# Transformer layer with causal attention and a sine-modulated feed-forward network

A Trainium2 kernel in raw Bass, and a series of changes to it. Each change is traced through the code, then its result is given.

The kernel runs three phases that pass data through the DRAM tensors `qk_parts`, `v_parts` and `x1`: normalisation with the Q, K and V products, attention with the output projection, and a feed-forward network. Float32 operands are split into a high and a low part, V into three parts, and TensorE sums the products named in `PASSES`. In attention a slot schedule staggers scores, exponentials, high and low parts, weighing, turning and projection, with rings of `PR`, `HR` and `YR` slots. In the feed-forward phase a first block loads and splits the weights with `split_weights` and prepares small vectors, and a second block loops over 16 chunks of 512 rows. Counting semaphores raised by finished instructions and DMA loads order the engines against each other.

## The inputs

The reference program's inputs, by name, type and shape:

~~~text
L0_attn_h: float32 [8, 1024, 512]
L0_attn_Wqvk: float32 [512, 1536]
L0_attn_Wo: float32 [512, 512]
L0_ffn_W1: float32 [512, 2048]
L0_ffn_b1: float32 [2048]
L0_ffn_quantum_phases: float32 [2048]
L0_ffn_quantum_weights_real: float32 [2048]
L0_ffn_quantum_weights_imag: float32 [2048]
L0_ffn_W2: float32 [2048, 512]
L0_ffn_b2: float32 [512]
~~~

## The kernel

This version passes the check below. Parts that the changes do not touch are left out, as marked.

~~~python
import math
from contextlib import ExitStack
import concourse.bass as bass
from concourse import mybir
F32 = mybir.dt.float32
F32R = mybir.dt.float32r
BF16 = mybir.dt.bfloat16
F16 = mybir.dt.float16
ALU = mybir.AluOpType
ACT = mybir.ActivationFunctionType
AX_X = mybir.AxisListType.X
P = 128
BATCH, SEQ, D = 8, 1024, 512
HEADS, HD = 16, 32
FF = 2048
CH = 512
TPC = CH // P
KT = D // P
CPB = SEQ // CH
NCH = BATCH * CPB
HPG = P // HD
GROUPS = HEADS // HPG
EPS = 1e-5
VP = 3
VF = HD + 1
VH = VP * VF
VROW = HEADS * VH
START = 1
MASKED = -1e30
PASSES = ((0, 0), (0, 1), (1, 0))
def split_weights(block, loads, raw, sem_loaded, sem_hi, sem_lo, after_loads=None, last_scalar=None,
                  first_vector=None):
    R = len(raw)
    @block.sync
    def _(sp):
        for n, (src, _at) in enumerate(loads):
            if n >= R:
                sp.wait_ge(sem_lo, n - R + 1)
            sp.dma_start(raw[n % R], src).then_inc(sem_loaded[n % R], 16)
        if after_loads:
            after_loads(sp)
    @block.scalar
    def _(act):
        for n, (_src, at) in enumerate(loads):
            act.wait_ge(sem_loaded[n % R], 16 * (n // R + 1))
            act.activation(at(0), raw[n % R], ACT.Copy).then_inc(sem_hi, 1)
        if last_scalar:
            last_scalar(act)
    @block.vector
    def _(dve):
        if first_vector:
            first_vector(dve)
        for n, (_src, at) in enumerate(loads):
            dve.wait_ge(sem_hi, n + 1)
            dve.tensor_tensor(at(1), raw[n % R], at(0).bitcast(F32), ALU.subtract).then_inc(sem_lo, 1)
def identity_matrix(pool, tile, sem):
    pool.memset(tile, 0.0).then_inc(sem, 1)
    pool.wait_ge(sem, 1)
    pool.affine_select(out=tile, in_=tile, compare_op=ALU.not_equal, fill=1.0, base=0,
                       pattern=[[-1, P]], channel_multiplier=1).then_inc(sem, 1)
def qkv_phase(nc, x, w_qvk, qk_parts, v_parts):
    MM = 12
    QK = 8
    BANKS = 6
    STAGE = 4
    SCHED = [("mm", m) for m in range(6)] + [("tr", 0), ("mm", 6), ("tr", 1), ("mm", 7), ("tr", 2), ("mm", 8),
                                             ("tr", 3), ("mm", 9), ("mm", 10), ("mm", 11)]
    ctx = ExitStack()
    with ctx:
        def sb(name, shape, dt=F32):
            return ctx.enter_context(nc.sbuf_tensor(name, shape, dt))
        def sem(name):
            return ctx.enter_context(nc.semaphore("q_" + name))
        w = sb("q_w", [P, 2, KT, 3 * D], F32R)
        raw = sb("q_raw", [P, KT, 3 * D])
        xin = sb("q_x", [P, 2, TPC, D])
        xT = sb("q_xT", [P, 2, 2, KT, CH], F32R)
# ... lines 78 to 89 left out
        pt = ctx.enter_context(nc.psum_tensor("q_pt", [P, 2, CH], F32))
        pm = ctx.enter_context(nc.psum_tensor("q_pm", [P, BANKS, CH], F32))
# ... lines 92 to 104 left out
            def first_chunks(sp):
                for e in range(2):
                    sp.dma_start(xin[:, e], x_v[e]).then_inc(x_loaded[e], 16)
# ... lines 108 to 111 left out
            def _(pool):
                identity_matrix(pool, ident[:, :], ident_set)
                pool.memset(half[:, :], -0.5).then_inc(half_set, 1)
                pool.memset(eps[:, :], EPS).then_inc(half_set, 1)
                pool.memset(zeros[:, :, :], 0.0).then_inc(half_set, 1)
                pool.memset(vstage[:, :, :, 0, HD:VF], 1.0).then_inc(half_set, 1)
                pool.memset(vstage[:, :, :, 1:VP, HD:VF], 0.0).then_inc(half_set, 1)
        with nc.Block() as block:
            @block.sync
            def _(sp):
                def load(n, e):
                    sp.dma_start(xin[:, e], x_v[n]).then_inc(x_loaded[e], 16)
                def store(i, e):
                    n = 2 * i + e
                    for m in range(QK):
                        sp.wait_ge(qk_lo, QK * n + m + 1 + QK)
                        sp.dma_start(qk_parts[i, m].rearrange("l p t -> p l t")[:, :, e * CH:(e + 1) * CH],
                                     stage[:, m % STAGE].bitcast(F32)).then_inc(stored[m % STAGE], 16)
                    sp.wait_ge(v_out, TPC * n + TPC + TPC)
                    sp.dma_start(v_parts[i].rearrange("(c t p) f -> c p t f", p=P, t=TPC)[e],
                                 vstage[:, :, :, :, :].rearrange("p t h a f -> p t (h a f)")).then_inc(v_stored, 16)
                for s in (*stored, v_stored):
                    sp.sem_inc(s, START)
                with sp.Fori(0, BATCH - 1) as i:
                    for e in range(2):
                        sp.wait_ge(tr_done, KT * (2 * i + e) + KT)
                        load(2 * i + e + 2, e)
                        store(i, e)
                for e in range(2):
                    store(BATCH - 1, e)
                for s in stored:
                    sp.wait_ge(s, 16 * (QK // STAGE) * NCH + START)
                sp.wait_ge(v_stored, 16 * NCH + START)
            @block.gpsimd
            def _(pool):
                def rstd_of(n, e):
                    pool.wait_ge(mv_done, n + 1)
                    pool.tensor_tensor(ve[:, e], mv[:, e, :, 1], eps[:, :], ALU.add).then_inc(ve_done, 1)
                    pool.wait_ge(ve_done, n + 1)
                    pool.tensor_tensor(rstd[:, e], ve[:, e], half[:, :], ALU.pow).then_inc(rstd_done, 1)
                def v_low_parts(n):
                    for t in range(TPC):
                        m = TPC * n + t
                        pool.wait_ge(v_rest, m + 1 + TPC)
                        pool.tensor_tensor(vstage[:, t, :, 1, 0:HD], vrest[:, t % 2], zeros[:, :, :], ALU.add
                                           ).then_inc(v_second, 1)
                        pool.wait_ge(v_second, m + 1)
                        pool.tensor_tensor(vstage[:, t, :, 2, 0:HD], vrest[:, t % 2], vstage[:, t, :, 1, 0:HD],
                                           ALU.subtract).then_inc(v_out, 1)
                rstd_of(0, 0)
                with pool.Fori(0, BATCH - 1) as i:
                    for e in range(2):
                        rstd_of(2 * i + e + 1, 1 - e)
                        v_low_parts(2 * i + e)
                rstd_of(NCH - 1, 1)
                for n in (NCH - 2, NCH - 1):
                    v_low_parts(n)
# ... lines 169 to 222 left out
            def _(act):
                act.sem_inc(v_out, TPC)
                def transposed_hi(n, e, k):
                    act.wait_ge(tr_done, KT * n + k + 1)
                    act.activation(xT[:, e, 0, k, :], pt[:, k % 2, :], ACT.Copy).then_inc(tr_hi, 1)
                def chunk(i, e, last):
                    n = 2 * i + e
                    for kind, m in SCHED:
                        if kind == "tr":
                            if not last:
                                transposed_hi(n + 1, 1 - e, m)
                            continue
                        act.wait_ge(mm_done, MM * n + m + 1)
                        if m < QK:
                            act.wait_ge(stored[m % STAGE], 16 * (2 * n + m // STAGE) + START)
                            act.activation(stage[:, m % STAGE, 0], pm[:, m % BANKS, :], ACT.Copy).then_inc(qk_hi, 1)
                        else:
                            if m == QK:
                                act.wait_ge(v_stored, 16 * n + START)
                            act.activation(vstage[:, m - QK, :, 0, 0:HD],
                                           pm[:, m % BANKS, :].rearrange("p (h f) -> p h f", f=HD), ACT.Copy
                                           ).then_inc(v_first, 1)
                for k in range(KT):
                    transposed_hi(0, 0, k)
                with act.Fori(0, BATCH - 1) as i:
                    for e in range(2):
                        chunk(i, e, False)
                for e in range(2):
                    chunk(BATCH - 1, e, e == 1)
            @block.tensor
            def _(pe):
# ... lines 254 to 261 left out
                def output(n, e, m):
# ... lines 263 to 265 left out
                    elif before + MM < QK:
                        pe.wait_ge(qk_lo, QK * n + before + MM + 1)
                    else:
                        pe.wait_ge(v_rest, TPC * n + before + MM - QK + 1)
                    if m == 0:
                        pe.wait_ge(tr_lo, KT * n + KT)
                    terms = [(k, a, b) for k in range(KT) for a, b in PASSES]
                    for j, (k, a, b) in enumerate(terms):
                        if m < QK:
                            col = m * P if m < GROUPS else 2 * D + (m - GROUPS) * P
                            lhs, rhs = w[:, a, k, col:col + P], xT[:, e, b, k, :]
                        else:
                            lhs, rhs = xT[:, e, b, k, (m - QK) * P:(m - QK + 1) * P], w[:, a, k, D:2 * D]
                        last = pe.matmul(pm[:, m % BANKS, :], lhs, rhs, start=(j == 0), stop=(j == len(terms) - 1))
                    last.then_inc(mm_done, 1)
                def chunk(i, e, last):
                    n = 2 * i + e
                    for kind, m in SCHED:
                        if kind == "mm":
                            output(n, e, m)
                        elif not last:
                            transposes(n + 1, 1 - e, m)
                for k in range(KT):
# ... lines 289 to 292 left out
                for e in range(2):
                    chunk(BATCH - 1, e, e == 1)
QT = SEQ // P
QC = 256
TQ = QC // P
NC = SEQ // QC
STEPS = [(c, j) for c in range(NC) for j in range(TQ * (c + 1))]
NS = len(STEPS)
LAST_OF_C = [max(k for k, (c, _j) in enumerate(STEPS) if c == cc) for cc in range(NC)]
UNITS = GROUPS
def score_pieces():
    out = []
    for i in range(QT):
        for half in range(i // TPC + 1):
            n = min((i + 1) * P - half * CH, CH)
            per = CH // n
            out += [(i, half, list(range(h, h + per)), n) for h in range(0, HPG, per)]
    return out
LAG = 6
TURN_AT = [k + LAG + 2 for k in LAST_OF_C]
PIECES = score_pieces()
PIECES_AT = dict(enumerate((3, 3, 3, 2, 2, 2, 1, 2, 2, 3, 2, 2, 2, 2, 2, 3, 2)))
MAX_AT = 17
V_FREE_AT = LAG + 1
Q_FREE_AT = LAST_OF_C[CH // QC - 1] + 1
K_FREE_AT = max(k for k, (_c, j) in enumerate(STEPS) if j < TPC) + 1
WO_AT = list(range(10, 10 + 4 * QT, 2))
WO_AT_LAST = [10, 11, 12, 13, 14, 15, 16, 17, 19, 20, 21, 22, 28, 29, 30, 31]
DH = D // 2
WO_SMALL, WO_NORM, WO_ADD, WO_STORE = 1, 2, 3, 4
TAIL = WO_AT_LAST[-1] + WO_STORE + 1 - NS
assert sum(PIECES_AT.values()) == len(PIECES)
FIRST_OF_SECOND = next(m for m, (i, _half, _heads, _n) in enumerate(PIECES) if i >= TPC)
class Stage:
    def __init__(self, before, this, after):
        self.before, self.this, self.after = before, this, after
        self.wo_at = (WO_AT if after else WO_AT_LAST, WO_AT if this else WO_AT_LAST)
        self.slots = [(u, k) for u in range(UNITS if this else 1) for k in range(NS if this else TAIL)]
        self.work = self.shared_work()
    def earlier(self, u, k, lag):
        s = u * NS + k - lag
        if s < 0:
            return (s // NS, s % NS) if self.before else None
        return (s // NS, s % NS) if self.this else None
    def tiles(self, u, k, lag):
        return [(b, m // 2) for b, m in self.halves(u, k, lag) if m % 2]
    def halves(self, u, k, lag):
        s = u * NS + k - lag
        for m, (this, before) in enumerate(zip(*self.wo_at)):
            if s == this + (UNITS - 1) * NS and self.this:
                yield 0, m
            if s == before - NS and self.before:
                yield -1, m
    def shared_work(self):
        out = []
        for u, k in self.slots:
            if self.this and (u < UNITS - 1 or self.after):
                n = sum(PIECES_AT.get(kk, 0) for kk in range(k))
                out += [(u, k, "piece", u + 1, m) for m in range(n, n + PIECES_AT.get(k, 0))]
                if k == MAX_AT:
                    out.append((u, k, "max", u + 1, 0))
            for c, at in enumerate(TURN_AT):
                e = self.earlier(u, k, at)
                if e and e[1] == 0:
                    out.append((u, k, "turn", e[0], c))
            out += [(u, k, "wo", b, m) for b, m in self.halves(u, k, 0)]
        return out
    def at(self, u, k):
        return [(n, what, unit, m) for n, (uu, kk, what, unit, m) in enumerate(self.work) if (uu, kk) == (u, k)]
FIRST, MIDDLE, LAST, DRAIN = Stage(False, True, True), Stage(True, True, True), Stage(True, True, False), \
    Stage(True, False, False)
AHEAD = [("piece", m) for m in range(len(PIECES))] + [("max", 0)]
# ... lines 365 to 372 left out
def wait(engine, sem, count):
    if not (isinstance(count, int) and count <= 0):
        engine.wait_ge(sem, count)
def attention_phase(nc, x, w_o, qk_parts, v_parts, x1):
    SCALE = 1.0 / math.sqrt(D)
    KQ = 3 * HD
    KM = KQ + 2
    PR, HR, YR = 5, 10, 4
    LIFT = 8 * math.log(2)
    ctx = ExitStack()
    with ctx:
        def sb(name, shape, dt=F32):
            return ctx.enter_context(nc.sbuf_tensor("a_" + name, shape, dt))
        def ps(name, shape):
            return ctx.enter_context(nc.psum_tensor("a_" + name, shape, F32))
        def sem(name):
            return ctx.enter_context(nc.semaphore("a_" + name))
# ... lines 390 to 444 left out
        def load_x(sp, i, t):
            sp.dma_start(xr[:, t % 2, :], x_v[i, t]).then_inc(xr_loaded[t % 2], 16)
# ... lines 447 to 460 left out
            def _(pool):
                identity_matrix(pool, ident[:, :], const)
                pool.memset(identb[:, :], 0.0).then_inc(const, 1)
                pool.memset(mask_q[:, :], 0.0).then_inc(const, 1)
                pool.memset(mask_k[:, :], 0.0).then_inc(const, 1)
                pool.wait_ge(const, 5)
                pool.affine_select(out=identb[:, :], in_=identb[:, :], compare_op=ALU.not_equal, fill=1.0, base=0,
                                   pattern=[[-1, P]], channel_multiplier=1)
                pool.affine_select(out=mask_q[:, :], in_=mask_q[:, :], compare_op=ALU.is_ge, fill=MASKED, base=0,
                                   pattern=[[-1, P]], channel_multiplier=1)
                pool.affine_select(out=mask_k[:, :], in_=mask_k[:, :], compare_op=ALU.is_ge, fill=MASKED, base=0,
                                   pattern=[[1, P]], channel_multiplier=-1)
                pool.memset(half[:, :], -0.5)
                pool.memset(eps[:, :], EPS)
                pool.memset(minus[:, :], -1.0)
                pool.memset(lift[:, :], LIFT).then_inc(const, 1)
                for b in range(2):
                    pool.wait_ge(const, 6 + b)
                    pool.memset(kp[b][KQ:KM, :, :].bitcast(F32), 1.0).then_inc(const, 1)
        with nc.Block() as block:
# ... lines 481 to 490 left out
            def _(sp):
# ... lines 492 to 496 left out
                def run(i, stage):
                    for u, k in stage.slots:
                        v = UNITS * i + u
                        if k == 0 and stage.this and (u < UNITS - 1 or stage.after) and not (stage is FIRST and u == 0):
                            sp.wait_ge(st_done, NS * v)
                            load_qk(sp, i, u + 1, 1, True)
                            load_qk(sp, i, u + 1, 1, False)
                        if k == V_FREE_AT and stage.this and (u < UNITS - 1 or stage.after) and \
                                not (stage is FIRST and u == 0):
                            sp.wait_ge(pv_done, NS * v)
                            load_v(sp, i, u + 1)
                        if k == Q_FREE_AT and stage.this and (u < UNITS - 2 or stage.after):
                            sp.wait_ge(st_done, NS * v + Q_FREE_AT)
                            load_qk(sp, i, u + 2, 0, True)
                        if k == K_FREE_AT and stage.this and (u < UNITS - 2 or stage.after):
                            sp.wait_ge(st_done, NS * v + K_FREE_AT)
                            load_qk(sp, i, u + 2, 0, False)
                        for b, t in stage.tiles(u, k, WO_STORE):
                            sp.wait_ge(y_done, QT * (i + b) + t + 1)
                            sp.dma_start(x1_v[i + b + 2, t], y[:, t % YR, :]).then_inc(y_stored[t % YR], 16)
                            if t + 2 < QT:
# ... lines 518 to 528 left out
                for s in y_stored:
                    sp.wait_ge(s, 16 * BATCH * QT // YR)
            @block.tensor
            def _(pe):
# ... lines 533 to 542 left out
                def shared(i, at, before, what, unit, m, stage):
# ... lines 544 to 550 left out
                    elif what == "max":
                        pe.wait_ge(max_ready, UNITS * i + unit + 1)
                        last = pe.transpose(pw[0:HPG * QT, bank, 0:P], mx[:, :, :].rearrange("p h i -> p (h i)"),
                                            ident[:, :])
                    elif what == "turn":
                        pe.wait_ge(o_done, NC * (UNITS * i + unit) + m + 1)
                        for t in range(TQ):
                            last = pe.transpose(pw[:, bank, t * P:(t + 1) * P], o[:, m % 2, t, :], ident[:, :])
# ... lines 559 to 569 left out
                def scores(i, u, k, heads):
                    c, j = STEPS[k]
                    b, slot, v = u % 2, k % 2, UNITS * i + u
                    if heads[0] == 0:
                        if k == 0:
                            pe.wait_ge(nm_stored, 32 * v + 32)
                        wait(pe, exp_done, NS * v + k - 1)
                    for h in heads:
                        diagonal = j >= TQ * c
# ... lines 579 to 586 left out
                def weigh(i, u, k, t):
# ... lines 588 to 592 left out
                    if t == first:
                        pe.wait_ge(lo_done, NS * v + k + 1)
                        if k == 0:
                            pe.wait_ge(v_loaded[b], 16 * (2 * i + u // 2 + 1))
# ... lines 597 to 607 left out
                PARTS = 2 + TQ
# ... lines 609 to 624 left out
            def _(act):
                def exponentials(i, u, k):
                    v, off = UNITS * i + u, first_query(k)
                    wait(act, lo_done, NS * v + k - PR + 1)
                    act.wait_ge(st_done, NS * v + k + 1)
                    act.activation(prob[:, k % PR, :, off:QC], pst[:, k % 2, :, off:QC], ACT.Exp, scale=SCALE,
                                   bias=lift[:, :]).then_inc(exp_done, 1)
                def high(i, u, k):
                    v, off = UNITS * i + u, first_query(k)
                    act.wait_ge(exp_done, NS * v + k + 1)
                    wait(act, pv_done, NS * v + k - HR + 1)
                    act.activation(prob_hi[:, k % HR, :, off:QC], prob[:, k % PR, :, off:QC], ACT.Copy
                                   ).then_inc(hi_done, 1)
                def wo_norm(i, t):
                    act.wait_ge(small_done, 4 * (QT * i + t) + 4)
                    act.activation(y[:, t % YR, :], y[:, t % YR, :], ACT.Identity, bias=small[:, t % YR, 3:4],
                                   scale=small[:, t % YR, 1:2]).then_inc(y_norm, 1)
                def run(i, stage):
                    for u, k in stage.slots:
                        if stage.this:
                            exponentials(i, u, k)
                        e = stage.earlier(u, k, 1)
                        if e:
                            high(i, *e)
                        for b, t in stage.tiles(u, k, WO_NORM):
                            wo_norm(i + b, t)
                run_all(act, run)
            @block.vector
            def _(dve):
                def maxima(i, at, before, what, unit, m, bank):
# ... lines 655 to 664 left out
                    else:
                        v = UNITS * i + unit
                        wait(dve, nm_stored, 32 * v)
                        src = pw[0:HPG * QT, bank, 0:P]
                        dve.tensor_scalar(nm[:, 0, :], src, -1.0, None, ALU.mult).then_inc(nm_hi, 1)
                        dve.wait_ge(nm_hi, v + 1)
                        dve.scalar_tensor_tensor(nm[:, 1, :], src, -1.0, nm[:, 0, :].bitcast(F32), ALU.mult,
                                                 ALU.subtract).then_inc(released, 1)
                def sums(i, u, c, t):
                    dve.wait_ge(pv_done, NS * (UNITS * i + u) + STEPS.index((c, TQ * c + t)) + 1)
                    if t == 0:
                        wait(dve, o_done, NC * (UNITS * i + u) + c)
                    dve.tensor_reduce(osum[:, t], acc[:, t, 0:HPG * VH].rearrange("p (h a f) -> p h f a", a=VP, f=VF),
                                      AX_X, ALU.add).then_inc(acc_read, 1)
# ... lines 679 to 686 left out
                def turned(i, u, c, at, before, bank):
                    cols = slice(c * QC, (c + 1) * QC)
                    dve.wait_ge(work_done, before + at + 1)
                    dve.tensor_copy(oT[:, 0, u % UNITS, cols], pw[:, bank, 0:QC]).then_inc(oT_hi, 1)
                    dve.wait_ge(oT_hi, NC * (UNITS * i + u) + c + 1)
                    dve.tensor_tensor(oT[:, 1, u % UNITS, cols], pw[:, bank, 0:QC],
                                      oT[:, 0, u % UNITS, cols].bitcast(F32), ALU.subtract).then_inc(released, 1)
                def wo_stats(i, m, at, before, bank):
                    t, part = m // 2, m % 2
# ... lines 696 to 698 left out
                    if part == 0:
                        wait(dve, y_stored[s], 16 * (QT // YR * i + t // YR))
                    dve.tensor_copy(y[:, s, part * DH:(part + 1) * DH], pw[:, bank, 0:DH]).then_inc(released, 1)
                    if part == 1:
# ... lines 703 to 729 left out
            def _(pool):
                def low(i, u, k):
                    v, off = UNITS * i + u, first_query(k)
                    pool.wait_ge(hi_done, NS * v + k + 1)
                    pool.tensor_tensor(prob_lo[:, k % HR, :, off:QC], prob[:, k % PR, :, off:QC],
                                       prob_hi[:, k % HR, :, off:QC], ALU.subtract).then_inc(lo_done, 1)
# ... lines 736 to 748 left out
                def wo_add(i, t):
                    n, s = QT * i + t, t % YR
                    pool.wait_ge(y_norm, n + 1)
                    pool.wait_ge(xr_loaded[t % 2], 16 * (QT // 2 * i + t // 2 + 1))
                    pool.tensor_tensor(y[:, s, :], y[:, s, :], xr[:, t % 2, :], ALU.add).then_inc(y_done, 1)
                def run(i, stage):
# ... lines 755 to 763 left out
def ffn_phase(nc, x1, w1, b1, phases, w_real, w_imag, w2, b2, out):
    TWO_PI = 2 * math.pi
    TURN = 6.283185
    PI_IN = 3.1415925
    SLOPE = 0.1
    ROUND = 1.5 * 2 ** 23
# ... lines 770 to 772 left out
    NF = FF // P
    HB = 3
    AR = 2
    STATS_AT, APPLY_AT = 6, 8
    TR_AT = {10: 0, 11: 1, 12: 2, 13: 3}
    POST_AT = (2, 4)
    ctx = ExitStack()
    with ctx:
        def sb(name, shape, dt=F32):
            return ctx.enter_context(nc.sbuf_tensor("f_" + name, shape, dt))
        def sem(name):
            return ctx.enter_context(nc.semaphore("f_" + name))
        w1s = sb("w1", [P, 2, KT, FF], F32R)
        w2s = sb("w2", [P, 2, NF, D], F32R)
        xT = sb("xT", [P, 2, 2, KT, CH], F32R)
        xin = sb("x", [P, 2, TPC, D])
# ... lines 789 to 792 left out
        whole = hidden_work[:, 2:4]
        b2s = sb("b2", [P, D])
        ident = sb("ident", [P, P])
        vec_rows = sb("vec_rows", [4 * NF, P])
        vec = sb("vec", [P, 4, NF])
        tmp = sb("tmp", [P, 12, NF])
        coef = sb("coef", [P, NF])
        turn0 = sb("turn0", [P, NF])
        stats = sb("stats", [P, 2, TPC, 6])
        seen = sb("seen", [P, 1])
# ... lines 803 to 807 left out
        ph = ctx.enter_context(nc.psum_tensor("f_ph", [P, HB, CH], F32))
        pt = ctx.enter_context(nc.psum_tensor("f_pt", [P, CH], F32))
        py = ctx.enter_context(nc.psum_tensor("f_py", [P, TPC, D], F32))
        w_loaded = [sem(f"w_loaded{n}") for n in range(3)]
        w_hi, w_lo = sem("w_hi"), sem("w_lo")
        const, vec_loaded, b2_loaded = sem("const"), sem("vec_loaded"), sem("b2_loaded")
        vec_turned, vec_step, trig = sem("vec_turned"), sem("vec_step"), sem("trig")
        x_loaded = [sem(f"x_loaded{e}") for e in range(2)]
        stats_done, mv_done, ve_done, rstd_done = sem("stats_done"), sem("mv_done"), sem("ve_done"), sem("rstd_done")
        normed, tr_done, tr_hi, tr_lo = sem("normed"), sem("tr_done"), sem("tr_hi"), sem("tr_lo")
        h_done, arg_done, whole_done, frac_done = sem("h_done"), sem("arg_done"), sem("whole_done"), sem("frac_done")
        sin_done, q_done, relu_done, act_hi, act_lo = (sem(n) for n in ("sin_done", "q_done", "relu_done", "act_hi",
                                                                        "act_lo"))
        w2_used, w2_done, y_read, y_normed, y_final, y_stored = (sem(n) for n in ("w2_used", "w2_done", "y_read", "y_normed", "y_final",
                                                                         "y_stored"))
        x1_v = x1[2:BATCH + 2].rearrange("b (c t p) d -> (b c) p t d", p=P, t=TPC)
        out_v = out.rearrange("b (c t p) d -> (b c) p t d", p=P, t=TPC)
        raw = [a.rearrange("p t d -> p (t d)") for a in (xin[:, 1], work[:, :, :], hidden_work[:, :, :])]
        b2_rows = b2.rearrange("(o d) -> o d", o=1).broadcast_to([P, D])
        with nc.Block() as wblock:
            pieces = [(w1[k * P:(k + 1) * P, :], (lambda part, k=k: w1s[:, part, k, :])) for k in range(KT)]
            pieces += [(w2.rearrange("(g k p) d -> g p k d", k=4, p=P)[g],
                        (lambda part, g=g: w2s[:, part, 4 * g:4 * g + 4, :].rearrange("p k d -> p (k d)")))
                       for g in range(NF // 4)]
            def first_chunk(sp):
                sp.dma_start(xin[:, 0], x1_v[0]).then_inc(x_loaded[0], 16)
            def vectors(dve):
                steps = [0]
                def then(ins):
                    steps[0] += 1
                    ins.then_inc(vec_step, 1)
                    dve.wait_ge(vec_step, steps[0])
                bias, th, wr, wi = (vec[:, n, :] for n in range(4))
                turns, thr, sin_a, cos_a, over, sin_t, cos_t = (tmp[:, n, :] for n in range(7))
                dve.wait_ge(vec_turned, 1)
                then(dve.tensor_copy(vec[:, :, :].rearrange("p v f -> p (v f)"), pt[:, 0:4 * NF]))
                then(dve.tensor_scalar(turns, th, 1 / TWO_PI, ROUND, ALU.mult, ALU.add))
                then(dve.tensor_scalar(turns, turns, -ROUND, None, ALU.add))
                then(dve.scalar_tensor_tensor(thr, turns, -C1, th, ALU.mult, ALU.add))
                then(dve.scalar_tensor_tensor(thr, turns, -C2, thr, ALU.mult, ALU.add))
                then(dve.scalar_tensor_tensor(thr, turns, -C3, thr, ALU.mult, ALU.add))
                then(dve.tensor_scalar(sin_a, thr, PI_IN, -PI_IN, ALU.min, ALU.max))
                then(dve.tensor_scalar(cos_a, thr, math.pi / 2, None, ALU.add))
                then(dve.tensor_scalar(over, cos_a, PI_IN, -TWO_PI, ALU.is_gt, ALU.mult))
                then(dve.tensor_tensor(cos_a, cos_a, over, ALU.add))
                then(dve.tensor_scalar(cos_a, cos_a, PI_IN, -PI_IN, ALU.min, ALU.max))
                then(dve.scalar_tensor_tensor(turn0[:, :], bias, SLOPE, thr, ALU.mult, ALU.add))
                then(dve.tensor_scalar(turn0[:, :], turn0[:, :], 1 / TWO_PI, None, ALU.mult))
            def sines(act):
                act.wait_ge(vec_step, 11)
                act.activation(tmp[:, 5, :], tmp[:, 2, :], ACT.Sin).then_inc(trig, 1)
                act.activation(tmp[:, 6, :], tmp[:, 3, :], ACT.Sin).then_inc(trig, 1)
            split_weights(wblock, pieces, raw, w_loaded, w_hi, w_lo, first_chunk, sines, vectors)
            @wblock.tensor
            def _(pe):
                pe.wait_ge(vec_loaded, 64)
                pe.wait_ge(const, 2)
                pe.transpose(pt[:, 0:4 * NF], vec_rows[:, :], ident[0:4 * NF, 0:4 * NF]).then_inc(vec_turned, 1)
            @wblock.gpsimd
            def _(pool):
                identity_matrix(pool, ident[:, :], const)
                pool.memset(half[:, :], -0.5)
                pool.memset(eps[:, :], EPS)
                for n, v in enumerate((b1, phases, w_real, w_imag)):
                    pool.dma_start(vec_rows[n * NF:(n + 1) * NF, :], v.rearrange("(f p) -> f p", p=P)
                                   ).then_inc(vec_loaded, 16)
                pool.dma_start(b2s[:, :], b2_rows).then_inc(b2_loaded, 16)
                pool.wait_ge(vec_loaded, 64)
                pool.wait_ge(b2_loaded, 16)
        with nc.Block() as block:
            @block.sync
            def _(sp):
                def load(n, e):
                    sp.dma_start(xin[:, e], x1_v[n]).then_inc(x_loaded[e], 16)
                def finish(n):
                    sp.wait_ge(y_final, n + 1)
                    sp.dma_start(out_v[n], work[:, :, :]).then_inc(y_stored, 16)
                sp.sem_inc(y_stored, START)
                load(1, 1)
                with sp.Fori(0, BATCH - 1) as i:
                    for e in range(2):
                        finish(2 * i + e)
                        load(2 * i + e + 2, e)
                for e in range(2):
                    finish(2 * (BATCH - 1) + e)
                sp.wait_ge(y_stored, 16 * NCH + START)
            @block.gpsimd
            def _(pool):
                def rstd_of(number, which):
                    pool.wait_ge(mv_done, number + 1)
                    pool.tensor_tensor(ve[:, which], mv[:, which, :, 1], eps[:, :], ALU.add).then_inc(ve_done, 1)
                    pool.wait_ge(ve_done, number + 1)
                    pool.tensor_tensor(rstd[:, which], ve[:, which], half[:, :], ALU.pow).then_inc(rstd_done, 1)
                rstd_of(0, 1)
                rstd_of(1, 1)
                with pool.Fori(1, NCH - 1) as n:
                    rstd_of(2 * n, 0)
                    rstd_of(2 * n + 1, 1)
                rstd_of(2 * NCH - 2, 0)
                rstd_of(2 * NCH - 1, 0)
            @block.vector
            def _(dve):
                def statistics(number, which, src):
                    for t in range(TPC):
                        last = dve.bn_stats(stats[:, which, t, :], src[:, t, :])
                    last.then_inc(stats_done, 1)
                    dve.wait_ge(stats_done, number + 1)
                    dve.tensor_copy(seen[:, :], stats[:, which, 0, 0:1])
                    for t in range(TPC):
                        last = dve.bn_aggr(mv[:, which, t, :], stats[:, which, t, :])
                    last.then_inc(mv_done, 1)
                def scale(number, which, dst, src, done):
                    dve.wait_ge(rstd_done, number + 1)
                    for t in range(TPC):
                        last = dve.tensor_scalar(dst[:, t, :], src[:, t, :], mv[:, which, t, 0:1],
                                                 rstd[:, which, t:t + 1], ALU.subtract, ALU.mult)
                    last.then_inc(done, 1)
# ... lines 925 to 935 left out
                def chunk(i, e, first, last):
                    n = 2 * i + e
                    number = 2 * n
                    for f in range(NF + 1):
                        F = NF * n + f
# ... lines 941 to 948 left out
                        if f >= 1:
                            r = (f - 1) % AR
                            dve.wait_ge(act_hi, F)
                            dve.tensor_tensor(act_r[:, r, 1, :], arg[:, 1 - s, :], act_r[:, r, 0, :].bitcast(F32),
                                              ALU.subtract).then_inc(act_lo, 1)
                        if f < NF:
                            dve.wait_ge(sin_done, F + 1)
                            dve.scalar_tensor_tensor(whole[:, s, :], arg[:, s, :], coef[:, f:f + 1], ph[:, f % HB, :],
                                                     ALU.mult, ALU.add).then_inc(q_done, 1)
                        if f == POST_AT[0] and not first:
                            post_stats(n - 1, number)
                        if f == POST_AT[1] and not first:
                            post_residual(n - 1, 1 - e, number)
                        if f == STATS_AT and not last:
                            dve.wait_ge(x_loaded[1 - e], 16 * (i + 1 + e))
                            statistics(number + 1, 1, xin[:, 1 - e])
                        if f == APPLY_AT and not last:
                            if not first:
                                dve.wait_ge(y_stored, 16 * n + START)
                            scale(number + 1, 1, work, xin[:, 1 - e], normed)
                        if f in TR_AT and not last:
                            transposed_lo(n + 1, 1 - e, TR_AT[f])
                    if not last:
                        dve.wait_ge(tr_done, KT * (n + 2))
                    else:
                        dve.wait_ge(y_stored, 16 * n + START)
                    for t in range(TPC):
                        dve.wait_ge(w2_done, TPC * n + t + 1 + START)
                        dve.tensor_tensor(work[:, t, :], py[:, t, :], b2s[:, :], ALU.add).then_inc(y_read, 1)
                for s in (q_done, y_read, act_lo):
                    dve.sem_inc(s, START)
                steps = [13]
                def then(ins):
                    steps[0] += 1
                    ins.then_inc(vec_step, 1)
                    dve.wait_ge(vec_step, steps[0])
                wr, wi, sin_t, cos_t = vec[:, 2, :], vec[:, 3, :], tmp[:, 5, :], tmp[:, 6, :]
                dve.wait_ge(trig, 2)
                then(dve.tensor_tensor(cos_t, cos_t, wr, ALU.mult))
                then(dve.tensor_tensor(sin_t, sin_t, wi, ALU.mult))
                then(dve.tensor_tensor(cos_t, cos_t, sin_t, ALU.add))
                then(dve.tensor_tensor(cos_t, cos_t, wi, ALU.mult))
                then(dve.tensor_scalar(coef[:, :], cos_t, SLOPE, None, ALU.mult))
                dve.wait_ge(x_loaded[0], 16)
                statistics(0, 1, xin[:, 0])
                scale(0, 1, work, xin[:, 0], normed)
                for k in range(KT):
                    transposed_lo(0, 0, k)
                chunk(0, 0, True, False)
                chunk(0, 1, False, False)
                with dve.Fori(1, BATCH - 1) as i:
                    for e in range(2):
                        chunk(i, e, False, False)
                for e in range(2):
                    chunk(BATCH - 1, e, False, e == 1)
                post_stats(NCH - 1, 2 * NCH - 1)
                post_residual(NCH - 1, 1, 2 * NCH - 1)
            @block.scalar
            def _(act):
                def transposed_hi(n, e, k):
                    act.wait_ge(tr_done, KT * n + k + 1)
                    act.activation(xT[:, e, 0, k, :], pt[:, :], ACT.Copy).then_inc(tr_hi, 1)
                def chunk(i, e, last):
                    n = 2 * i + e
                    for f in range(NF + 1):
                        F = NF * n + f
                        s = f % 2
                        if f < NF:
                            act.wait_ge(h_done, F + 1)
                            act.wait_ge(act_lo, NF * n + max(f - 1, 0) + START)
                            act.activation(arg[:, s, :], ph[:, f % HB, :], ACT.Identity, bias=turn0[:, f:f + 1],
                                           scale=SLOPE / TWO_PI).then_inc(arg_done, 1)
                        if f >= 1:
                            r = (f - 1) % AR
                            act.wait_ge(q_done, F + START)
                            act.activation(arg[:, 1 - s, :], whole[:, 1 - s, :], ACT.Relu,
                                           bias=vec[:, 0, f - 1:f]).then_inc(relu_done, 1)
                            if f - 1 >= AR:
                                act.wait_ge(w2_used, (NF - 1) * n + f - AR)
                            else:
                                act.wait_ge(w2_done, TPC * n + START)
                            act.wait_ge(relu_done, F)
                            act.activation(act_r[:, r, 0, :], arg[:, 1 - s, :], ACT.Copy).then_inc(act_hi, 1)
                        if f < NF:
                            act.wait_ge(frac_done, F + 1)
                            act.activation(arg[:, s, :], whole[:, s, :], ACT.Sin, scale=TURN).then_inc(sin_done, 1)
                        if f in TR_AT and not last:
                            transposed_hi(n + 1, 1 - e, TR_AT[f])
                for k in range(KT):
                    transposed_hi(0, 0, k)
                with act.Fori(0, BATCH - 1) as i:
                    for e in range(2):
                        chunk(i, e, False)
                for e in range(2):
                    chunk(BATCH - 1, e, e == 1)
            @block.tensor
            def _(pe):
# ... lines 1046 to 1053 left out
                def hidden(n, e, f):
                    pe.wait_ge(q_done, NF * n + (f - HB + 1 if f >= HB else 0) + START)
                    if f == 0:
                        pe.wait_ge(tr_lo, KT * n + KT)
# ... lines 1058 to 1062 left out
                def output(n, f):
                    pe.wait_ge(act_lo, NF * n + f + 1 + START)
                    if f == 0:
                        pe.wait_ge(y_read, TPC * n + START)
# ... lines 1067 to 1091 left out
def layer(nc, x, w_qvk, w_o, w1, b1, phases, w_real, w_imag, w2, b2, out):
    qk_parts = nc.dram_tensor("qk_parts", [BATCH, 2 * GROUPS, 2, P, SEQ], F32, kind="Internal").ap()
    v_parts = nc.dram_tensor("v_parts", [BATCH, SEQ, VROW], BF16, kind="Internal").ap()
    x1 = nc.dram_tensor("x1", [BATCH + 2, SEQ, D], F32, kind="Internal").ap()
# ... lines 1096 to 1098 left out
_INS = ["L0_attn_h", "L0_attn_Wqvk", "L0_attn_Wo", "L0_ffn_W1", "L0_ffn_b1", "L0_ffn_quantum_phases",
        "L0_ffn_quantum_weights_real", "L0_ffn_quantum_weights_imag", "L0_ffn_W2", "L0_ffn_b2"]
_OUTS = [((BATCH, SEQ, D), "float32")]
def kernel(**inputs):
# ... lines 1103 to 1108 left out
    for name in _INS:
        a = _np.ascontiguousarray(inputs[name])
        arrays[f"in_{name}_dram"] = a
        args.append(nc.dram_tensor(f"in_{name}_dram", a.shape, _mybir.dt.from_np(a.dtype), kind="ExternalInput").ap())
    for i, (shape, dtype) in enumerate(_OUTS):
        dt = _mybir.dt.from_np(_np.dtype(dtype))
        args.append(nc.dram_tensor(f"out_{i}_dram", shape, dt, kind="ExternalOutput").ap())
# ... lines 1116 to 1120 left out
~~~

## The check

Each version is built for the chip and then run in the instruction-level simulator with its race detector on. The run must end, and the outputs must be finite and agree with the reference within bounds. A version can fail by a data race (a PSUM bank conflict among them), a semaphore race, a deadlock, NaN or inf, wrong values, a read of memory that it has not written, or a refusal by the build. The simulator fills memory that was never written with NaN and refuses most reads of bytes that still belong to an earlier tile.

## Change 1, to the kernel above

~~~diff
--- before.py
+++ after.py
@@ -28,11 +28,13 @@
 START = 1
 MASKED = -1e30
 PASSES = ((0, 0), (0, 1), (1, 0))
-def split_weights(block, loads, raw, sem_loaded, sem_hi, sem_lo, after_loads=None, last_scalar=None,
-                  first_vector=None):
+def split_weights(block, loads, raw, sem_loaded, sem_hi, sem_lo, after_loads=None, before_loads=None,
+                  last_scalar=None, first_vector=None):
     R = len(raw)
     @block.sync
     def _(sp):
+        if before_loads:
+            before_loads(sp)
         for n, (src, _at) in enumerate(loads):
             if n >= R:
                 sp.wait_ge(sem_lo, n - R + 1)
@@ -829,8 +831,13 @@
             pieces += [(w2.rearrange("(g k p) d -> g p k d", k=4, p=P)[g],
                         (lambda part, g=g: w2s[:, part, 4 * g:4 * g + 4, :].rearrange("p k d -> p (k d)")))
                        for g in range(NF // 4)]
+            def small_vectors(sp):
+                for n, v in enumerate((b1, phases, w_real, w_imag)):
+                    sp.dma_start(vec_rows[n * NF:(n + 1) * NF, :], v.rearrange("(f p) -> f p", p=P)
+                                 ).then_inc(vec_loaded, 16)
             def first_chunk(sp):
                 sp.dma_start(xin[:, 0], x1_v[0]).then_inc(x_loaded[0], 16)
+                sp.dma_start(b2s[:, :], b2_rows).then_inc(b2_loaded, 16)
             def vectors(dve):
                 steps = [0]
                 def then(ins):
@@ -857,7 +864,8 @@
                 act.wait_ge(vec_step, 11)
                 act.activation(tmp[:, 5, :], tmp[:, 2, :], ACT.Sin).then_inc(trig, 1)
                 act.activation(tmp[:, 6, :], tmp[:, 3, :], ACT.Sin).then_inc(trig, 1)
-            split_weights(wblock, pieces, raw, w_loaded, w_hi, w_lo, first_chunk, sines, vectors)
+            split_weights(wblock, pieces, raw, w_loaded, w_hi, w_lo, first_chunk, small_vectors,
+                          sines, vectors)
             @wblock.tensor
             def _(pe):
                 pe.wait_ge(vec_loaded, 64)
@@ -868,12 +876,6 @@
                 identity_matrix(pool, ident[:, :], const)
                 pool.memset(half[:, :], -0.5)
                 pool.memset(eps[:, :], EPS)
-                for n, v in enumerate((b1, phases, w_real, w_imag)):
-                    pool.dma_start(vec_rows[n * NF:(n + 1) * NF, :], v.rearrange("(f p) -> f p", p=P)
-                                   ).then_inc(vec_loaded, 16)
-                pool.dma_start(b2s[:, :], b2_rows).then_inc(b2_loaded, 16)
-                pool.wait_ge(vec_loaded, 64)
-                pool.wait_ge(b2_loaded, 16)
         with nc.Block() as block:
             @block.sync
             def _(sp):
~~~

The loads of `vec_rows` and `b2s` move from the GpSimd queue to the sync queue through a new `before_loads` hook and `first_chunk`, and GpSimd's waits on `vec_loaded` and `b2_loaded` go away. Two things are to be checked: whether the transpose of `vec_rows` starts only after all four loads have landed, and whether every VectorE read of `b2s` is ordered after its load.

`small_vectors` raises `vec_loaded` by 16 for each of its four loads, one per 16-row group of `vec_rows`. The count is 64 only when all four are complete, and `pe.wait_ge(vec_loaded, 64)` stands before the transpose. `before_loads(sp)` runs ahead of the loop whose `sp.wait_ge(sem_lo, n - R + 1)` needs VectorE, while VectorE opens with `dve.wait_ge(vec_turned, 1)`. The four loads wait on nothing, so the transpose starts and reads finished rows.

`first_chunk` loads `b2s` on the sync queue. In the second block sync then issues `load(1, 1)`, which gives `x_loaded[1]` its first 16. Both loads span 128 partitions and use all 16 DMA engines. The Trainium skill, page "DMA: Bandwidth & Descriptors", states that a semaphore increment lands only after every earlier write from that engine.

In `chunk(0, 0, True, False)` VectorE waits at `f == STATS_AT` for `x_loaded[1]` to reach 16. The adds that read `b2s` follow the `f` loop, so the whole of `b2s` has landed.

Verdict: it passes the check.

Result: the version passed the check.

## Change 2, on top of change 1

~~~diff
--- before.py
+++ after.py
@@ -876,6 +876,12 @@
                 identity_matrix(pool, ident[:, :], const)
                 pool.memset(half[:, :], -0.5)
                 pool.memset(eps[:, :], EPS)
+                for n, v in enumerate((b1, phases, w_real, w_imag)):
+                    pool.dma_start(vec_rows[n * NF:(n + 1) * NF, :], v.rearrange("(f p) -> f p", p=P)
+                                   ).then_inc(vec_loaded, 16)
+                pool.dma_start(b2s[:, :], b2_rows).then_inc(b2_loaded, 16)
+                pool.wait_ge(vec_loaded, 64)
+                pool.wait_ge(b2_loaded, 16)
         with nc.Block() as block:
             @block.sync
             def _(sp):
@@ -992,6 +998,7 @@
                 then(dve.tensor_tensor(cos_t, cos_t, wi, ALU.mult))
                 then(dve.tensor_scalar(coef[:, :], cos_t, SLOPE, None, ALU.mult))
                 dve.wait_ge(x_loaded[0], 16)
+                dve.wait_ge(b2_loaded, 16)
                 statistics(0, 1, xin[:, 0])
                 scale(0, 1, work, xin[:, 0], normed)
                 for k in range(KT):
~~~

GpSimd again loads `vec_rows` and `b2s` and waits for them, beside the sync queue's loads of the same buffers, and VectorE gains a wait on `b2_loaded`. Two things are to be checked: whether `vec_loaded` at 64 means that all of `vec_rows` has landed and stays unwritten during the transpose, and whether the writes of `b2s` are ordered against each other and its reads.

`small_vectors` issues four loads on the sync queue, and the restored GpSimd loop issues four more to the same rows, each with `.then_inc(vec_loaded, 16)`. The count now ends at 128, so 64 can come from loads 0 and 1 of both queues while rows 32 to 63 are unloaded. The first pair already collides. Sync loads `b1` into rows 0 to 15 with no wait in front, and GpSimd reaches the same load after waiting only on `const`; `pool.wait_ge(vec_loaded, 64)` stands behind the loop. The Trainium skill, "DMA: Bandwidth & Descriptors", gives a kernel only the completion semaphore to order two DMAs. The two writes of `vec_rows` race.

`b2s` also has two unordered writers, and `dve.wait_ge(b2_loaded, 16)` covers 16 of 32. That fault is met later: sync reaches its `b2s` load after eight weight loads, five of them behind `w_lo`, and VectorE's first `w_lo` increment follows the transpose of `vec_rows`.

Verdict: it fails with a data race.

Result: the version failed with a data race.

~~~text
RaceCondition: Single-core race (core 0)
WRITE(f_vec_rows) without proper synchronization with prior op WRITE(f_vec_rows) that updates f_vec_loaded to 16, but this WRITE only waited on f_vec_loaded >= 0. Both are SDMA packets (numbered per (queue, engine) ring, over the whole run, in the order their producers registered them): prior is packets on HWDGE queue of SP (qSPDynamicHW) engines 0,1,2,3,4,5,6,7,8,9,10,11,12,13,14,15 (#776 on engine 0); current is packets on SWDGE queue 0 (qPoolDynamic) engines 0,1,2,3,4,5,6,7,8,9,10,11,12,13,14,15 (#0 on engine 0): different DMA queues, and nothing but a waited semaphore orders packets across [cut]
[cut]
~~~

## Change 3, on top of change 1

~~~diff
--- before.py
+++ after.py
@@ -992,6 +992,7 @@
                 then(dve.tensor_tensor(cos_t, cos_t, wi, ALU.mult))
                 then(dve.tensor_scalar(coef[:, :], cos_t, SLOPE, None, ALU.mult))
                 dve.wait_ge(x_loaded[0], 16)
+                dve.wait_ge(b2_loaded, 16)
                 statistics(0, 1, xin[:, 0])
                 scale(0, 1, work, xin[:, 0], normed)
                 for k in range(KT):
~~~

VectorE now waits for `b2_loaded` to reach 16 before the first `statistics` call, while the loads stay on the sync queue. Two things are to be checked: whether that wait orders the `b2s` load before every `tensor_tensor` in `chunk` that reads `b2s`, and whether the sync queue issues that load without depending on anything VectorE does after the wait.

`first_chunk` holds the one load of `b2s`, `sp.dma_start(b2s[:, :], b2_rows).then_inc(b2_loaded, 16)`, so a count of 16 means that this load is complete. VectorE's new wait stands ahead of `statistics(0, 1, xin[:, 0])`, `scale` and `chunk(0, 0, True, False)`. The reads are the four adds `dve.tensor_tensor(work[:, t, :], py[:, t, :], b2s[:, :], ALU.add)` that end each `chunk`. They come later in VectorE's own program, so the wait orders the load before every one of them.

Sync reaches that load after a loop of eight pieces, `KT` = 4 of `w1` and `NF // 4` = 4 of `w2`. With three buffers in `raw` it waits for `w_lo` at 1 to 5. VectorE raises `w_lo` to 8 in the first block, before the program that holds the new wait.

VectorE's own start needs `vec_turned`, hence the transpose, hence `vec_loaded` at 64 and `const` at 2. `small_vectors` issues its four loads before the loop's first wait, and `identity_matrix` on GpSimd raises `const` twice. The chain runs forward only, and the wait is met.

Verdict: it passes the check.

Result: the version passed the check.
